# A change to a kernel

A Trainium2 kernel in raw Bass. Each change is traced through the code before it is run; then its result is given, and at the end why.

## The inputs

The reference program's inputs, by name, type and shape:

~~~text
L0_attn_hidden_states: float32 [4, 512, 256]
L0_attn_norm1_w: float32 [256]
L0_attn_in_proj_w: float32 [256, 1288]
L0_attn_conv_w: float32 [768, 4]
L0_attn_conv_b: float32 [768]
L0_attn_dt_bias: float32 [8]
L0_attn_A_log: float32 [8]
L0_attn_D_param: float32 [8]
L0_attn_mixer_norm_w: float32 [512]
L0_attn_out_proj_w: float32 [512, 256]
L0_attn_norm2_w: float32 [256]
L0_attn_gate_w: float32 [256, 704]
L0_attn_up_w: float32 [256, 704]
L0_attn_down_w: float32 [704, 256]
L0_ffn_gate_w: float32 [256, 8]
L0_ffn_w1: float32 [8, 256, 896]
L0_ffn_w2: float32 [8, 896, 256]
L0_ffn_w3: float32 [8, 256, 896]
~~~

## The kernel

This version passes the check below. Parts that the changes do not touch are left out, as marked.

~~~python
from contextlib import ExitStack
import numpy as np
import concourse.bass as bass
from concourse import mybir
P = 128
SEQS, SEQ = 4, 512
TOKENS = SEQS * SEQ
CH = SEQ // P
D = 256
KD = D // P
INNER = 512
HEADS, HD = 8, 64
STATE = 128
CONV = INNER + 2 * STATE
CB = CONV // P
TAPS = 4
PROJ = 2 * INNER + 2 * STATE + HEADS
INTER = 704
JB = -(-INTER // P)
REST = INTER - (JB - 1) * P
assert 2 * REST == P
E, TOP = 8, 2
# ... lines 23 to 29 stand in the diff
EXPERT = 2 * KD * M + MB * D
EARLY = 2
assert EARLY % 2 == 0 and E % 2 == 0 and TILES % 2 == 1
LN_EPS, RMS_EPS = 1e-5, 1e-6
SERIES = 8
LEAST = -3.0e38
F32 = mybir.dt.float32
I32 = mybir.dt.int32
ALU = mybir.AluOpType
ACT = mybir.ActivationFunctionType
AX = mybir.AxisListType.X
C_ID, C_UPTO, C_AFTER, C_BEFORE, C_ONES = 0, P, 2 * P, 3 * P, 4 * P
C_RANK = 5 * P
C_FULL = C_RANK + E
C_TILE = C_FULL + LIST + 1
C_ROW = C_TILE + TILES
# ... lines 46 to 52 stand in the diff
V_DTB = V_CB + CB
V_ALOG = V_DTB + HEADS
V_D = V_ALOG + HEADS
N_VEC = V_D + HEADS
def constants():
    c = np.zeros((P, N_CONST), np.float32)
    r = np.arange(P)
    c[:, C_ID:C_ID + P] = np.eye(P)
    c[:, C_UPTO:C_UPTO + P] = r[:, None] <= r[None, :]
    c[:, C_AFTER:C_AFTER + P] = r[:, None] > r[None, :]
    c[:, C_BEFORE:C_BEFORE + P] = r[:, None] < r[None, :]
# ... lines 64 to 70 stand in the diff
    c[:, C_POW:C_POW + 4] = -0.5
    return c
class Steps:
    def __init__(self, eng, sem, length):
        self.eng, self.sem, self.length = eng, sem, length
    def start(self, n):
        self.n, self.k = n, 0
    def then(self, ins):
        self.k += 1
        assert self.k <= self.length
        ins.then_inc(self.sem, 1)
        self.eng.wait_ge(self.sem, self.n * self.length + self.k)
    def end(self):
        assert self.k == self.length, (self.k, self.length)
def nth(n, per, k):
    return n * per + (k + 1)
def build(nc, hidden, vecs, consts, in_proj, out_proj, gate_w, up_w, down_w,
          router_w, w1, w2, w3, out):
    xn_rows = nc.dram_tensor("xn_rows", [TOKENS + P, D], F32).ap()
    cum_rows = nc.dram_tensor("cum_rows", [SEQS * CH * HEADS, P], F32).ap()
    ctx = ExitStack()
    with ctx:
        def sem(name):
            return ctx.enter_context(nc.semaphore(name))
        COLS = 53200
        big = ctx.enter_context(nc.sbuf_tensor("big", [P, COLS], F32))
        at = [0]
        def cols(*shape):
            n = int(np.prod(shape))
            a = at[0]
            at[0] += n
            assert at[0] <= COLS, at[0]
            v = big[:, a:a + n]
            if len(shape) == 2:
                v = v.rearrange("p (a b) -> p a b", b=shape[1])
            if len(shape) == 3:
                v = v.rearrange("p (a b c) -> p a b c", b=shape[1], c=shape[2])
            return v
# ... lines 109 to 130 left out
        st = cols(INNER)
        ab = cols(D)
        junk_y = cols(INNER)
        SOON = at[0] // EXPERT
        wgate = cols(KD, INTER - REST)
        wup = cols(KD, INTER - REST)
        wlast = cols(KD, P)
        wdown = cols(JB, D)
        x = cols(SEQS * CH, D)
        h1 = cols(CH, D)
        h2T = cols(KD, SEQ)
        sg = cols(2, SEQ)
        hid = cols(JB, SEQ)
        xn = cols(CH, D)
        xnT = cols(2 * KD, P)
        junk_h = cols(D)
        dec = (cols(3, CH, HEADS), cols(3, CH, HEADS))
        dtx, dta, dtu, dtd, dtr, dts, dts2, dtq, dtp, dtl, dA = (cols(CH, HEADS) for _ in range(11))
        dtv = (cols(CH, HEADS), cols(CH, HEADS))
        st6 = cols(CH, 6)
        mv = tuple(cols(CH, 2) for _ in range(SEQS))
        rs = tuple(cols(CH) for _ in range(SEQS))
        ve, rr, t4a, t4b, ssy, ry, vy, ssh, rh, vh, ve2, rs2 = (cols(CH) for _ in range(12))
        st6b = cols(CH, 6)
        mv2 = cols(CH, 2)
        cums = cols(CH, HEADS)
        cumT = cols(P)
        late_end = at[0]
        at[0] = (EARLY + 1) * EXPERT
        hot_token = tuple(cols(CH * TOP, E * LIST) for _ in range(SEQS))
        hot_weight = tuple(cols(CH * TOP, E * LIST) for _ in range(SEQS))
        hot_slot = tuple(cols(CH * TOP, P) for _ in range(SEQS))
        lists = cols(2 * P)
        upto_q = cols(CH * TOP, LIST + 1)
        is_q = cols(CH * TOP, LIST)
# ... lines 166 to 172 stand in the diff
        xg = cols(2, KD * P)
        xT = cols(KD, P)
        sa = cols(2, HALF)
        ha = cols(MB, P)
        hTs = cols(2, MB * P)
        ys = cols(D)
        full = cols(E, LIST)
        at[0] = max(at[0], late_end)
        cst = cols(N_CONST)
        vec = cols(N_VEC)
        wr = cols(KD, E)
        aneg = cols(HEADS)
        lg, req, rsc, rq, sel, rpos = (cols(CH, E) for _ in range(6))
        picked = tuple(cols(CH, TOP, E) for _ in range(SEQS))
        picked_pos = cols(CH, TOP, E)
        rmx, rmx2, rm1, rm2, rd, re_, rden = (cols(CH) for _ in range(7))
        slotf = tuple(cols(CH, TOP) for _ in range(SEQS))
        token = cols(CH, TOP)
# ... lines 191 to 202 stand in the diff
        wts = cols(TILES)
        gidx = cols(2).bitcast(I32)
        sidx = cols(1).bitcast(I32)
        ident = cst[:, C_ID:C_ID + P]
        tri_upto = cst[:, C_UPTO:C_UPTO + P]
        tri_after = cst[:, C_AFTER:C_AFTER + P]
        tri_before = cst[:, C_BEFORE:C_BEFORE + P]
        ones = cst[:, C_ONES:C_ONES + P]
        def expert_cols(e, off, n):
            return big[:, bass.ds(e * EXPERT + off, n)]
        ps = ctx.enter_context(nc.psum_tensor("ps", [P, 8 * 512], F32))
        def bank(k, n=1):
            return ps[:, k * 512:(k + n) * 512]
        STREAM = 3
        TURN0, TURN1, DIAG, STATES, MISC = 3, 4, 5, 6, 7
        M_DT, M_CUM, M_LG = D, D + 3 * CH * HEADS, 2 * D - CH * E
        PROJ_AT, MLP_AT = (0, 6, 16, 41), (26, 51, 66, 81)
        def xbc_bank(n, j):
            return (PROJ_AT[n] + j) % STREAM
        def z_bank(n, t):
            return (PROJ_AT[n] + CB + t) % STREAM if n > 0 else (DIAG, STATES)[t % 2]
        def gate_bank(n, j):
            return (MLP_AT[n] + 2 * j) % STREAM
        def up_bank(n, j):
            return (MLP_AT[n] + 2 * j + (1 if j < JB - 1 else 0)) % STREAM
        def down_bank(n, t):
            return (MLP_AT[n] + 2 * JB - 1 + t) % STREAM
        small_in, win_in, wout_in, wout_scaled, rest_in, x_first, x_rest = map(sem, ("small_in", "win_in", "wout_in", "wout_scaled", "rest_in", "x_first", "x_rest"))
        early_in, expert_in, zeroed, pads_out = map(sem, ("early_in", "expert_in", "zeroed", "pads_out"))
        aneg_exp, aneg_ready, run_zero, pad_zero = map(sem, ("aneg_exp", "aneg_ready", "run_zero", "pad_zero"))
        ln1_var, ln1_r, h_ready, hT_ps, hT0_taken, hT1_taken = map(sem, ("ln1_var", "ln1_r", "h_ready", "hT_ps", "hT0_taken", "hT1_taken"))
        dt_ps, dt_taken, dt_abs, dt_exp, dA_ready, dec_ps, dec_taken = map(sem, ("dt_ps", "dt_taken", "dt_abs", "dt_exp", "dA_ready", "dec_ps", "dec_taken"))
        xbc_ps, tap_done, conv_taken, xc_ready = map(sem, ("xbc_ps", "tap_done", "conv_taken", "xc_ready"))
        z_ps, z_taken = map(sem, ("z_ps", "z_taken"))
        xs_ps, xs_taken, bg_ps, bt_taken, gm_ready = map(sem, ("xs_ps", "xs_taken", "bg_ps", "bt_taken", "gm_ready"))
# ... lines 238 to 247 left out
        weighed, place_ready, hot_ready, hot_placed, lists_ps, lists_taken, chosen_ready, erow_ready, recT_ps, ids_ready = map(sem, ("weighed", "place_ready", "hot_ready", "hot_placed", "lists_ps", "lists_taken", "chosen_ready", "erow_ready", "recT_ps", "ids_ready"))
# ... lines 249 to 252 left out
        ln1_step, dt_step, conv_step, s_step, a_step, ln2_step, route_step, half_step, table_step = map(sem, ("ln1_step", "dt_step", "conv_step", "s_step", "a_step", "ln2_step", "route_step", "half_step", "table_step"))
# ... lines 254 to 258 left out
        def _(sp):
            xv = hidden.rearrange("(t p) d -> p t d", p=P)
            sp.dma_start(x[:, 0:CH, :], xv[:, 0:CH, :]).then_inc(x_first, 16)
            sp.dma_start(cst, consts).then_inc(small_in, 16)
            sp.dma_start(vec, vecs).then_inc(small_in, 16)
            sp.dma_start(win, in_proj.rearrange("(k p) n -> p k n", p=P)).then_inc(win_in, 16)
            sp.dma_start(wout, out_proj.rearrange("(k p) n -> p k n", p=P)).then_inc(wout_in, 16)
            sp.dma_start(x[:, CH:, :], xv[:, CH:, :]).then_inc(x_rest, 16)
            for w, full_part, half_part in ((gate_w, wgate, 0), (up_w, wup, REST)):
                w = w.rearrange("(k p) n -> p k n", p=P)
                sp.dma_start(full_part, w[:, :, 0:INTER - REST]).then_inc(rest_in, 16)
                sp.dma_start(wlast[:, :, half_part:half_part + REST], w[:, :, INTER - REST:INTER]).then_inc(rest_in, 16)
            sp.dma_start(wdown[:, 0:JB - 1, :], down_w[0:(JB - 1) * P, :].rearrange("(k p) n -> p k n", p=P)).then_inc(rest_in, 16)
            sp.dma_start(wdown[P - REST:P, JB - 1, :], down_w[(JB - 1) * P:INTER, :]).then_inc(rest_in, 16)
            sp.dma_start(wr, router_w.rearrange("(k p) n -> p k n", p=P)).then_inc(rest_in, 16)
            sp.wait_ge(zeroed, 1)
            sp.dma_start(xn_rows[TOKENS:, :], zero).then_inc(pads_out, 16)
            sp.dma_start(out[TOKENS:, :], zero).then_inc(pads_out, 16)
            def load_expert(e, done):
                a = e * EXPERT
                for w, off in ((w1, 0), (w3, KD * M)):
                    sp.dma_start(big[:, a + off:a + off + KD * M].rearrange("p (k n) -> p k n", k=KD),
                                 w[e].rearrange("(k p) n -> p k n", p=P)).then_inc(done, 16)
                sp.dma_start(big[:, a + 2 * KD * M:a + EXPERT].rearrange("p (k n) -> p k n", k=MB),
                             w2[e].rearrange("(k p) n -> p k n", p=P)).then_inc(done, 16)
            def load_next(e):
                if e > EARLY:
                    sp.wait_ge(expert_in, 48 * (e - EARLY))
                load_expert(e, expert_in)
            def spread(n):
                rows = cum_rows[n * CH * HEADS:(n + 1) * CH * HEADS, :]
                sp.wait_ge(cumT_taken, n + 1)
                sp.dma_start(rows, cumT[0:CH * HEADS, :]).then_inc(cum_out, 16)
                sp.wait_ge(cum_out, 16 * (n + 1))
                if n >= 2:
                    sp.wait_ge(y_ps, nth(n - 2, CH, CH - 1))
                for c in range(CH):
                    sp.dma_start(em[n % 2][:, c, :].unsqueeze(1),
                                 rows[c * HEADS:(c + 1) * HEADS, :].rearrange("(o h) l -> o (h l)", o=1).unsqueeze(0).to_broadcast([P, 1, HEADS * P])).then_inc(cum_in[c], 16)
            x1_rows = out[0:TOKENS, :].rearrange("(t p) d -> p t d", p=P)
            xn_tiles = xn_rows[0:TOKENS, :].rearrange("(t p) d -> p t d", p=P)
            def store_x1(n):
                q = slice(n * CH, (n + 1) * CH)
                sp.wait_ge(down_taken, nth(n, CH, CH - 1))
                sp.dma_start(x1_rows[:, q, :], x[:, q, :]).then_inc(x1_out, 16)
            def store_xn(n):
                sp.wait_ge(xn_ready, n + 1 if n < SEQS - 1 else SEQS + 1)
                sp.dma_start(xn_tiles[:, n * CH:(n + 1) * CH, :], xn).then_inc(xn_out, 16)
            spread(0)
            spread(1)
            spread(2)
            store_x1(0)
            spread(3)
            store_xn(0)
            store_x1(1)
            store_xn(1)
            sp.wait_ge(y4_ready, nth(2, CH, CH - 1))
            sp.wait_ge(pads_out, 32)
            for e in range(EARLY):
                load_expert(e, early_in)
            store_x1(2)
            store_xn(2)
            sp.wait_ge(o_taken, SEQS * CH)
            sp.wait_ge(ssy_ready, SEQS * CH)
            load_next(EARLY)
            store_x1(3)
            store_xn(3)
            sp.wait_ge(x1_out, 16 * SEQS)
            sp.wait_ge(xn_out, 16 * SEQS)
# ... lines 328 to 333 stand in the diff
        def _(pe):
            mm = nc.tensor.matmul
            def transposed(out_ap, in_ap, n=P):
                return nc.tensor.transpose(out_ap, in_ap, ident[0:n, 0:n])
            def hT_(n):
                pe.wait_ge(h_ready, n + 1)
                if n == 1:
                    pe.wait_ge(xs_taken, 1)
                    pe.wait_ge(gm_ready, 1)
                elif n > 1:
                    pe.wait_ge(bt_taken, n)
                    pe.wait_ge(yT_taken, nth(n - 2, CH, 2))
                for k in range(KD):
                    for t in range(CH):
                        last = transposed(bank(TURN0 + k)[:, t * P:(t + 1) * P], h[:, t, k * P:(k + 1) * P])
                    last.then_inc(hT_ps, 1)
            def dt_(n):
                if n == 0:
                    pe.wait_ge(win_in, 16)
                pe.wait_ge(hT0_taken, n + 1)
                pe.wait_ge(hT1_taken, n + 1)
                if n == 1:
                    pe.wait_ge(dec_taken, 1)
                elif n > 1:
                    pe.wait_ge(o_taken, nth(n - 2, CH, 2))
                for t in range(CH):
                    to = M_DT + t * HEADS
                    for k in range(KD):
                        last = mm(bank(MISC)[:, to:to + HEADS], hT[:, k, t * P:(t + 1) * P],
                                  win[:, k, PROJ - HEADS:PROJ], start=(k == 0), stop=(k == KD - 1))
                last.then_inc(dt_ps, 1)
            def dec_(n):
                pe.wait_ge(dA_ready, n + 1)
                pe.wait_ge(dt_taken, n + 1)
                if n > 1:
# ... lines 369 to 433 left out
            def diag(n, c):
# ... lines 435 to 440 left out
                for hh in range(HEADS):
                    last = mm(bank(DIAG)[:, hh * HD:(hh + 1) * HD], em[n % 2][:, c, hh * P:(hh + 1) * P],
# ... lines 443 to 550 left out
            def half_logits(part):
# ... lines 552 to 555 left out
                for t in range(ts.start, ts.stop):
                    for k in range(KD):
                        last = mm(bank(DIAG)[:, t * E:(t + 1) * E], h2T[:, k, t * P:(t + 1) * P], wr[:, k, :],
# ... lines 559 to 573 left out
            def choose():
                pe.wait_ge(lists_taken, 1)
                pe.wait_ge(chosen_ready, 1)
                pe.wait_ge(pos_taken, SEQS + 1)
                for i in range(2):
                    last = mm(bank(MISC)[:, i * TILES:(i + 1) * TILES], lists[:, i * P:(i + 1) * P], chosen, start=True, stop=True)
# ... lines 580 to 624 left out
            def keep_warm(bk, times):
                for _ in range(times):
                    mm(bank(bk)[:, 0:D], ident, cst[:, 0:D], start=True, stop=True)
            pe.wait_ge(small_in, 32)
            keep_warm(MISC, WARM_START)
# ... lines 630 to 789 left out
            keep_warm(DIAG, WARM_LAST)
            h2T_(3)
            xnT_(2, 0)
            mlp_gate(3, 0)
            mlp_up(3, 0)
            logits(2, 0)
            xnT_(2, 1)
            mlp_gate(3, 1)
            mlp_up(3, 1)
            logits(2, 1)
            for j in range(2, JB - 1):
                mlp_gate(3, j)
                mlp_up(3, j)
            positions(2)
            mlp_gate(3, JB - 1)
            for t in range(CH):
                mlp_down(3, t)
            turn_half(0)
            half_logits(0)
            place_(0, 0)
            place_(0, 1)
            place_(0, 2)
            place_(0, 3)
            turn_half(1)
            half_logits(1)
            place_(1, 0)
            place_(1, 1)
            place_(1, 2)
            place_(1, 3)
            positions(3, HALVES[0][1])
            place_(2, 0)
            place_(2, 1)
            place_(2, 2)
            place_(2, 3)
            positions(4, HALVES[1][1])
            place_(3, 0)
            place_(3, 1)
# ... lines 827 to 836 stand in the diff
                    last = transposed(bank(6)[:, k * P:(k + 1) * P], xg[:, half, k * P:(k + 1) * P])
                last.then_inc(xT_ps, 1)
            def expert_of(i):
                return pe.value_load(erow[0:1, bass.ds(i, 1)], min_val=0, max_val=E - 1)
            def up(e, off, bk, done):
                for k in range(KD):
                    for n in range(2):
                        last = mm(bank(bk + n)[:, 0:HALF], xT[:, k, :], expert_cols(e, off + k * M + n * HALF, HALF),
                                  start=(k == 0), stop=(k == KD - 1))
                last.then_inc(done, 1)
            def down(i, half, e, first=False):
                if isinstance(i, int) and i == TILES - 1:
                    pe.wait_ge(eT0_taken, 1)
                    pe.wait_ge(eT1_taken, 1)
                else:
                    pe.wait_ge(hT_turned, i + 1)
                if not first:
                    pe.wait_ge(yd_taken, i)
                for j in range(MB):
                    last = mm(bank(7)[:, 0:D], hTs[:, half, j * P:(j + 1) * P], expert_cols(e, 2 * KD * M + j * D, D),
                              start=(j == 0), stop=(j == MB - 1))
                last.then_inc(yd_ps, 1)
            def tile(pair, half, prev, nxt, second=False):
                i = pair * 2 + half
                e = expert_of(i)
                if prev:
                    e_down = expert_of(i - 1)
                pe.wait_ge(xT_taken, i + 1)
                if prev:
                    pe.wait_ge(a_taken, i)
                up(e, 0, 0, a_ps)
                if prev:
                    pe.wait_ge(b_taken, i)
                up(e, KD * M, 2, b_ps)
                if nxt:
# ... lines 872 to 881 left out
            with pe.Fori(E // 2, TILES // 2) as pair:
                for half in range(2):
                    tile(pair, half, True, True)
            tile(TILES // 2, 0, True, False)
            e_last = expert_of(TILES - 1)
            pe.wait_ge(b_taken, TILES)
# ... lines 888 to 890 left out
            down(TILES - 1, 0, e_last)
        @block.scalar
        def _(act):
# ... lines 894 to 974 left out
            def half_logits_copy(part):
# ... lines 976 to 978 left out
                A(lg[:, ts, :].rearrange("p a b -> p (a b)"), bank(DIAG)[:, ts.start * E:ts.stop * E], ACT.Copy).then_inc(lg_taken, 1)
# ... lines 980 to 1164 left out
            half_copy(0)
            half_logits_copy(0)
            half_exp(0)
            half_copy(1)
            half_logits_copy(1)
            half_exp(1)
            lists_copy()
            def xT_copy(i):
                act.wait_ge(xT_ps, i + 1)
                A(xT.rearrange("p k n -> p (k n)"), bank(6)[:, 0:D], ACT.Copy).then_inc(xT_taken, 1)
            def tile(i, prev, nxt):
                act.wait_ge(a_ps, i + 1)
                if prev:
                    act.wait_ge(b_taken, i)
                A(sa, bank(0, 2).rearrange("p (a b) -> p a b", a=2)[:, :, 0:HALF], ACT.Silu).then_inc(a_taken, 1)
                if nxt:
                    xT_copy(i + 1)
            xT_copy(0)
            tile(0, False, True)
            with act.Fori(1, TILES - 1) as i:
                tile(i, True, True)
            tile(TILES - 1, True, False)
            act.wait_ge(eT_ps, 1)
            A(hTs[:, 0, 4 * P:], bank(5)[:, 0:(MB - 4) * P], ACT.Copy).then_inc(eT1_taken, 1)
        @block.vector
        def _(v):
            V = nc.vector
            idle = cols(8)
            def pass_wait(k):
                V.memset(idle[:, k:k + 1], 0.0)
            ln1 = Steps(v, ln1_step, 2)
            dts_ = Steps(v, dt_step, 6 + SERIES)
            conv = Steps(v, conv_step, TAPS - 2)
            top_ = Steps(v, top_step, 11)
            weigh_ = Steps(v, weigh_step, 2)
# ... lines 1200 to 1206 stand in the diff
                ln1.start(n)
                for t in range(CH):
                    last = V.bn_stats(st6[:, t, :], x[:, n * CH + t, :])
                ln1.then(last)
                for t in range(CH):
                    last = V.bn_aggr(mv[n][:, t, :], st6[:, t, :])
                ln1.then(last)
                ln1.end()
                V.tensor_scalar_add(ve, mv[n][:, :, 1], LN_EPS).then_inc(ln1_var, 1)
            def ln1_h(n):
                v.wait_ge(ln1_r, n + 1)
                for t in range(CH):
                    last = V.tensor_scalar(h[:, t, :], x[:, n * CH + t, :],
                                           mv[n][:, t, 0:1], rr[:, t:t + 1], ALU.subtract, ALU.mult)
                last.then_inc(h_ready, 1)
            def hT1(n):
                v.wait_ge(hT_ps, nth(n, 2, 1))
                V.tensor_scalar(hT[:, 1, :], bank(TURN1), vec[:, V_N1 + 1:V_N1 + 2], None, ALU.mult).then_inc(hT1_taken, 1)
            def dt_abs_(n):
                v.wait_ge(dt_ps, nth(n, 1, 0))
                V.tensor_tensor(dtx, bank(MISC)[:, M_DT:M_DT + CH * HEADS].rearrange("p (a b) -> p a b", b=HEADS),
                                vec[:, V_DTB:V_DTB + HEADS].unsqueeze(1).to_broadcast([P, CH, HEADS]), ALU.add).then_inc(dt_taken, 1)
                v.wait_ge(dt_taken, nth(n, 1, 0))
                V.scalar_tensor_tensor(dta, dtx, -1.0, dtx, ALU.mult, ALU.max).then_inc(dt_abs, 1)
            def dt_softplus(n):
                dts_.start(n)
                v.wait_ge(dt_exp, nth(n, 1, 0))
                dts_.then(V.tensor_scalar_add(dtd, dtu, 2.0))
                dts_.then(V.reciprocal(dtr, dtd))
                dts_.then(V.tensor_tensor(dts, dtu, dtr, ALU.mult))
                dts_.then(V.tensor_tensor(dts2, dts, dts, ALU.mult))
                last = V.tensor_scalar(dtq, dts2, 1.0 / (2 * SERIES + 1), None, ALU.mult)
                for k in range(SERIES - 1, 0, -1):
                    dts_.then(last)
                    last = V.scalar_tensor_tensor(dtq, dtq, 1.0 / (2 * k + 1), dts2, ALU.add, ALU.mult)
                dts_.then(last)
                V.tensor_scalar(dtl, dtx, 0.0, None, ALU.max)
                dts_.then(V.scalar_tensor_tensor(dtp, dtq, 1.0, dts, ALU.add, ALU.mult))
                dts_.then(V.scalar_tensor_tensor(dtv[n % 2], dtp, 2.0, dtl, ALU.mult, ALU.add))
                dts_.end()
                V.tensor_tensor(dA, dtv[n % 2], aneg.unsqueeze(1).to_broadcast([P, CH, HEADS]), ALU.mult).then_inc(dA_ready, 1)
            def conv_taps(n, j):
                conv.start(n * CB + j)
                v.wait_ge(tap_done, nth(n, CB, j))
                for s in range(1, TAPS):
                    w = V_CW + j * TAPS + TAPS - 1 - s
                    last = V.scalar_tensor_tensor(xc[n % 2][:, j, s:SEQ], bank(xbc_bank(n, j))[:, 0:SEQ - s], vec[:, w:w + 1],
                                                  xc[n % 2][:, j, s:SEQ], ALU.mult, ALU.add)
# ... lines 1255 to 1260 left out
            def over_head(a, n=HD):
                return a.unsqueeze(2).to_broadcast([P, HEADS, n])
            def apart(n, c, part):
                v.wait_ge(cums_taken, n + 1)
                v.wait_ge(cum_in[c], 16 * (n + 1))
                for hh in range(part * HEADS // 2, (part + 1) * HEADS // 2):
                    q = slice(hh * P, (hh + 1) * P)
                    last = V.tensor_scalar(em[n % 2][:, c, q], em[n % 2][:, c, q], cums[:, c, hh:hh + 1], 0.0, ALU.subtract, ALU.min)
                last.then_inc(apart_ready, 1)
            def masked_G(n):
                v.wait_ge(bg_ps, n + 1)
                V.tensor_tensor(gm, bank(TURN1).rearrange("p (c l) -> p c l", c=CH),
                                tri_upto.unsqueeze(1).to_broadcast([P, CH, P]), ALU.mult).then_inc(gm_ready, 1)
            def scores(n, c):
                v.wait_ge(gm_ready, n + 1)
                v.wait_ge(decays, nth(n, CH, c))
                V.tensor_tensor(heads(em[n % 2][:, c, :]), heads(em[n % 2][:, c, :]),
                                gm[:, c, :].unsqueeze(1).to_broadcast([P, HEADS, P]), ALU.mult).then_inc(em_ready, 1)
# ... lines 1279 to 1286 left out
            def y_(n, c):
# ... lines 1288 to 1291 left out
                V.tensor_tensor(yz, bank(DIAG), sz[n % 2][:, c, :], ALU.mult).then_inc(y_taken, 1)
                v.wait_ge(y_taken, nth(n, CH, c))
                v.wait_ge(y3_ready, nth(n, CH, c))
                V.tensor_tensor(yb[:, c % 2, :], yb[:, c % 2, :], yz, ALU.add).then_inc(y4_ready, 1)
            def state(n, c):
# ... lines 1297 to 1299 left out
                else:
                    v.wait_ge(s_step, nth(n, CH - 2, c - 1))
                    V.tensor_tensor(st, st, bank(STATES), ALU.add).then_inc(s_taken, 1)
            def h1_(n, c):
                xt = x[:, n * CH + c, :]
                V.tensor_scalar(ab, xt, mv[n][:, c, 0:1], rs[n][:, c:c + 1], ALU.subtract, ALU.mult).then_inc(a_step, 1)
# ... lines 1306 to 1308 left out
                V.scalar_tensor_tensor(h1[:, c, :], bank(MISC)[:, 0:D], ry[:, c:c + 1], ab, ALU.mult, ALU.add).then_inc(o_taken, 1)
                v.wait_ge(o_taken, nth(n, CH, c))
                V.tensor_tensor(xt, xt, h1[:, c, :], ALU.add).then_inc(xh_ready, 1)
# ... lines 1312 to 1328 left out
            def xn_(n, ts=ALL, seq=None):
# ... lines 1330 to 1333 left out
                for t in range(ts.start, ts.stop):
                    last = V.tensor_scalar(xn[:, t, :], x[:, seq * CH + t, :],
                                           mv2[:, t, 0:1], rs2[:, t:t + 1], ALU.subtract, ALU.mult)
                last.then_inc(xn_ready, 1)
            def over_e(a, ts):
                return a[:, ts].unsqueeze(2).to_broadcast([P, ts.stop - ts.start, E])
            def over_t(a, ts):
                return a.unsqueeze(1).to_broadcast([P, ts.stop - ts.start, E])
            def pick(p, most, o, m, ts):
                top_.then(V.tensor_tensor(req[:, ts, :], p[:, ts, :], over_e(most, ts), ALU.is_equal))
                top_.then(V.tensor_tensor(rsc[:, ts, :], req[:, ts, :], over_t(cst[:, C_RANK:C_RANK + E], ts), ALU.mult))
                top_.then(V.tensor_reduce(m[:, ts], rsc[:, ts, :], AX, ALU.max))
                top_.then(V.tensor_tensor(o, rsc[:, ts, :], over_e(m, ts), ALU.is_equal))
            def route_pick(n, ts=ALL, seq=None):
# ... lines 1348 to 1350 left out
                top_.then(V.tensor_reduce(rmx[:, ts], lg[:, ts, :], AX, ALU.max))
                pick(lg, rmx, picked[seq][:, ts, 0, :], rm1, ts)
            def route_next(n, ts=ALL, seq=None):
                seq = n if seq is None else seq
                o1, o2 = (picked[seq][:, ts, k, :] for k in range(TOP))
                top_.then(V.scalar_tensor_tensor(rq[:, ts, :], o1, LEAST, lg[:, ts, :], ALU.mult, ALU.add))
                top_.then(V.tensor_reduce(rmx2[:, ts], rq[:, ts, :], AX, ALU.max))
# ... lines 1358 to 1361 left out
                V.tensor_tensor(sel[:, ts, :], o1, o2, ALU.add).then_inc(sel_ready, 1)
            def route_weigh(n, ts=ALL):
# ... lines 1364 to 1366 left out
                V.tensor_tensor(rd[:, ts], rmx2[:, ts], rmx[:, ts], ALU.subtract).then_inc(route_d, 1)
            def route_rec(n, ts=ALL, seq=None):
# ... lines 1369 to 1371 left out
                weigh_.then(V.tensor_scalar(rden[:, ts], re_[:, ts], 1.0, None, ALU.add))
# ... lines 1373 to 1375 left out
            def route_slots(n, ts=ALL, seq=None, steps=rt_):
# ... lines 1377 to 1379 left out
                for t in range(ts.start, ts.stop):
                    at_ = M_CUM + t * E
                    V.tensor_tensor(rpos[:, t, :], bank(MISC)[:, at_:at_ + E], run, ALU.add)
                    last = V.tensor_tensor(run, run, bank(MISC)[:, at_ + CH * E:at_ + (CH + 1) * E], ALU.add)
# ... lines 1384 to 1387 left out
                steps.then(V.tensor_tensor(picked_pos[:, ts, :, :], picked[seq][:, ts, :, :],
                                           rpos[:, ts, :].unsqueeze(2).to_broadcast([P, ts.stop - ts.start, TOP, E]), ALU.mult))
                steps.then(V.tensor_reduce(slotf[seq][:, ts, :], picked_pos[:, ts, :, :], AX, ALU.add))
# ... lines 1391 to 1393 left out
            def route_place(n, ts=ALL, seq=None):
# ... lines 1395 to 1397 left out
                firsts = cst[:, C_FULL:C_FULL + LIST + 1].unsqueeze(1).to_broadcast([P, m, LIST + 1])
# ... lines 1399 to 1401 left out
                hot_.then(V.tensor_tensor(upto_q[:, q, :], entries(slotf[seq], ts).unsqueeze(2).to_broadcast([P, m, LIST + 1]), firsts, ALU.is_ge))
                hot_.then(V.tensor_reduce(q1[:, q], upto_q[:, q, :], AX, ALU.add))
                V.scalar_tensor_tensor(entries(place[seq], ts), q1[:, q], -float(P), entries(slotf[seq], ts), ALU.mult, ALU.add).then_inc(place_ready, 1)
            def route_block(n, ts=ALL, seq=None):
                seq = n if seq is None else seq
                m = (ts.stop - ts.start) * TOP
                q = slice(ts.start * TOP, ts.stop * TOP)
                at_ = C_TOKEN + seq * CH
                V.tensor_tensor(is_q[:, q, :], upto_q[:, q, 0:LIST], upto_q[:, q, 1:LIST + 1], ALU.subtract)
                v.wait_ge(place_ready, n + 1)
                hot_.then(V.tensor_tensor(token[:, ts, :], cst[:, at_ + ts.start:at_ + ts.stop].unsqueeze(2).to_broadcast([P, m // TOP, TOP]),
                                          place[seq][:, ts, :], ALU.subtract))
                V.tensor_tensor(token_q[:, q, :], is_q[:, q, :], entries(token, ts).unsqueeze(2).to_broadcast([P, m, LIST]), ALU.mult)
                v.wait_ge(weighed, n + 1)
                hot_.then(V.tensor_tensor(weight_q[:, q, :], is_q[:, q, :], entries(weight[seq], ts).unsqueeze(2).to_broadcast([P, m, LIST]), ALU.mult))
                hot_.end()
            def route_list(n, i, ts=ALL, seq=None):
                seq = n if seq is None else seq
                m = (ts.stop - ts.start) * TOP
                q = slice(ts.start * TOP, ts.stop * TOP)
                v.wait_ge(hot_step, 4 * (n + 1))
                V.tensor_tensor((hot_token, hot_weight)[i][seq][:, q, :].rearrange("p k (e i) -> p k e i", e=E),
                                picked[seq][:, ts, :, :].rearrange("p t k e -> p (t k) e").unsqueeze(3).to_broadcast([P, m, E, LIST]),
                                (token_q, weight_q)[i][:, q, :].unsqueeze(2).to_broadcast([P, m, E, LIST]),
                                ALU.mult).then_inc(hot_ready, 1)
            def slots(n, ts=ALL, seq=None):
                seq = n if seq is None else seq
                m = (ts.stop - ts.start) * TOP
                q = slice(ts.start * TOP, ts.stop * TOP)
                v.wait_ge(place_ready, n + 1)
                V.tensor_tensor(hot_slot[seq][:, q, :], cst[:, C_SLOT:C_SLOT + P].unsqueeze(1).to_broadcast([P, m, P]),
                                entries(place[seq], ts).unsqueeze(2).to_broadcast([P, m, P]), ALU.is_equal).then_inc(hot_placed, 1)
            def table():
                v.wait_ge(pos_taken, SEQS + 1)
                tab.start(0)
                tab.then(V.tensor_tensor(full, run.unsqueeze(2).to_broadcast([P, E, LIST]),
                                         cst[:, C_FULL:C_FULL + LIST].unsqueeze(1).to_broadcast([P, E, LIST]), ALU.is_gt))
# ... lines 1439 to 1453 stand in the diff
                v.wait_ge(down_ps, nth(n, CH, t))
                V.tensor_tensor(xt, xt, bank(down_bank(n, t))[:, 0:D], ALU.add).then_inc(down_taken, 1)
                v.wait_ge(down_taken, nth(n, CH, t))
                V.bn_stats(st6b[:, t, :], xt).then_inc(ln2_step, 1)
            def ln2_stats(n, ts=ALL, bns=CH, before=0):
                v.wait_ge(ln2_step, n * (CH + 1) + bns + before)
                for t in range(ts.start, ts.stop):
                    last = V.bn_aggr(mv2[:, t, :], st6b[:, t, :])
                last.then_inc(ln2_step, 1)
                v.wait_ge(ln2_step, n * (CH + 1) + bns + before + 1)
                V.tensor_scalar_add(ve2[:, ts], mv2[:, ts, 1], LN_EPS).then_inc(ln2_var, 1)
            V.memset(zero, 0.0).then_inc(zeroed, 1)
            V.memset(run, 0.0).then_inc(run_zero, 1)
            V.memset(hid[0:P - REST, JB - 1, :], 0.0).then_inc(pad_zero, 1)
            V.memset(wdown[0:P - REST, JB - 1, :], 0.0).then_inc(pad_zero, 1)
            v.wait_ge(run_zero, 1)
            v.wait_ge(x_first, 16)
            ln1_stats(0)
            v.wait_ge(aneg_exp, 1)
            V.tensor_scalar(aneg, aneg, -1.0, None, ALU.mult).then_inc(aneg_ready, 1)
            v.wait_ge(aneg_ready, 1)
            ln1_h(0)
            hT1(0)
            dt_abs_(0)
            dt_softplus(0)
            conv_taps(0, 0)
            conv_taps(0, 1)
            conv_taps(0, 2)
            ln1_stats(1)
            conv_taps(0, 3)
            apart(0, 0, 0)
            apart(0, 0, 1)
            conv_taps(0, 4)
            conv_taps(0, 5)
            ln1_h(1)
# ... lines 1489 to 1659 left out
            route_block(0)
            slots(0)
            route_list(0, 0)
            route_list(0, 1)
            route_place(1)
            route_block(1)
            slots(1)
            route_list(1, 0)
            route_list(1, 1)
            route_place(2)
            route_block(2)
            slots(2)
            route_list(2, 0)
            route_list(2, 1)
            for part, (n, ts) in enumerate(HALVES):
                for t in range(ts.start, ts.stop):
                    add_mlp(3, t)
                    if t == CH - 2:
                        xn_(3, HALVES[0][1], 3)
                ln2_stats(3, ts, ts.stop, part)
            for n, ts in HALVES:
                if n < SEQS:
                    xn_(SEQS, HALVES[1][1], SEQS - 1)
                route_pick(n, ts, SEQS - 1)
                route_next(n, ts, SEQS - 1)
                route_weigh(n, ts)
                route_rec(n, ts, SEQS - 1)
                route_slots(n, ts, SEQS - 1, half_rt)
                route_place(n, ts, SEQS - 1)
                route_block(n, ts, SEQS - 1)
                slots(n, ts, SEQS - 1)
                route_list(n, 0, ts, SEQS - 1)
                route_list(n, 1, ts, SEQS - 1)
            table()
            v.wait_ge(recT_ps, 1)
# ... lines 1695 to 1700 stand in the diff
                    for c in range(P // SQ):
                        last = V.transpose(hTs[c * SQ:(c + 1) * SQ, half, :].rearrange("p (j t) -> p j t", j=MB)[:, :, q * SQ:(q + 1) * SQ],
                                           ha[q * SQ:(q + 1) * SQ, :, c * SQ:(c + 1) * SQ])
                last.then_inc(hT_turned, 1)
            def weigh(i, first=False):
                v.wait_ge(yd_ps, i + 1)
                if not first:
                    v.wait_ge(y_added, 16 * i)
                V.tensor_scalar(ys, bank(7)[:, 0:D], wts[:, bass.ds(i, 1)], None, ALU.mult).then_inc(yd_taken, 1)
            def tile(i, half, prev, second=False):
                v.wait_ge(b_ps, i + 1)
                v.wait_ge(a_taken, i + 1)
                if prev:
                    v.wait_ge(hT_turned, i)
                V.tensor_tensor(ha.rearrange("p a b -> p (a b)").rearrange("p (a b) -> p a b", a=2), sa,
                                bank(2, 2).rearrange("p (a b) -> p a b", a=2)[:, :, 0:HALF], ALU.mult).then_inc(b_taken, 1)
                if isinstance(i, int) and i == TILES - 1:
                    weigh(i - 1)
                    v.wait_ge(eT_ps, 1)
                    V.tensor_copy(hTs[:, 0, 0:4 * P], bank(4)).then_inc(eT0_taken, 1)
                    return
                turned(i, half)
                if prev:
                    weigh(i - 1, second)
            tile(0, 0, False)
            tile(1, 1, True, True)
            with v.Fori(1, TILES // 2) as pair:
                for half in range(2):
                    tile(pair * 2 + half, half, True)
            tile(TILES - 1, 0, True)
            weigh(TILES - 1)
        @block.gpsimd
        def _(g):
            G = nc.gpsimd
            idle = cols(8)
            def pass_wait(k):
                G.tensor_tensor(idle[:, k:k + 1], half[:, 0:1], half[:, 0:1], ALU.add)
            half = cst[:, C_POW:C_POW + 4]
            g_ln1 = Steps(g, pool_ln1, 4)
            def heads(a):
                return a.rearrange("p (h q) -> p h q", h=HEADS)
            def over_head(a, n=HD):
                return a.unsqueeze(2).to_broadcast([P, HEADS, n])
            def ln1_scale(n):
# ... lines 1745 to 1749 left out
                G.tensor_scalar(t4a, t4b, 1.0, RMS_EPS, ALU.mult, ALU.add).then_inc(pool_rh, 1)
# ... lines 1751 to 1762 left out
            def plus_x_D(n, c):
                g.wait_ge(xsd_ready, nth(n, CH, c))
                g.wait_ge(off_scaled, nth(n, CH - 1, c - 1))
                G.tensor_tensor(yb[:, c % 2, :], yb[:, c % 2, :], xsd[:, c % 2, :], ALU.add).then_inc(y2_ready, 1)
# ... lines 1767 to 1777 left out
            def scale_y(n, c):
                g.wait_ge(ssy_ready, nth(n, CH, c))
                G.tensor_scalar(vy[:, c:c + 1], ssy[:, c:c + 1], 1.0 / INNER, RMS_EPS, ALU.mult, ALU.add).then_inc(pool_ry, 1)
                g.wait_ge(pool_ry, nth(n, CH + 1, c))
                G.tensor_tensor(ry[:, c:c + 1], vy[:, c:c + 1], half[:, 0:1], ALU.pow).then_inc(ry_ready, 1)
            def scale_h(n):
                g.wait_ge(ssh_ready, nth(n, CH, CH - 1))
                G.tensor_scalar(vh, ssh, 1.0 / D, RMS_EPS, ALU.mult, ALU.add).then_inc(pool_ry, 1)
# ... lines 1786 to 1794 left out
            for k in range(4):
                last = G.tensor_tensor(wout[:, k, :], wout[:, k, :], vec[:, V_MN + k:V_MN + k + 1].to_broadcast([P, D]), ALU.mult)
# ... lines 1797 to 1843 left out
            def add_rows(i, first=False):
# ... lines 1845 to 1851 left out
                G.indirect_dma_start(out, bass.IndirectOffsetOnAxis(ap=sidx, axis=0), ys, None,
                                     compute_op=ALU.add, bounds_check=TOKENS + P - 1, oob_is_err=True).then_inc(y_added, 16)
            g.wait_ge(ids_ready, 1)
# ... lines 1855 to 1866 left out
            with g.Fori(0, TILES // 2 - 2) as pair:
# ... lines 1868 to 1873 left out
            for i in range(TILES - 4, TILES):
                add_rows(i)
            g.wait_ge(y_added, 16 * TILES)
_VECTORS = ("L0_attn_norm1_w", "L0_attn_mixer_norm_w", "L0_attn_norm2_w")
def kernel(**inputs):
    import concourse.bacc as bacc
    from concourse.bass_utils import run_bass_kernel_spmd
    a = {k: np.asarray(v) for k, v in inputs.items()}
    def down_partitions(v):
        return v.reshape(-1, P).T
    def all_partitions(v):
        return np.broadcast_to(v[None, :], (P, v.shape[0]))
    conv_w = a["L0_attn_conv_w"].reshape(CB, P, TAPS).transpose(1, 0, 2).reshape(P, CB * TAPS)
    vecs = np.concatenate(
# ... lines 1888 to 1897 left out
    arrays = {f"in_{k}": np.ascontiguousarray(v) for k, v in arrays.items()}
# ... lines 1899 to 1903 left out
    return np.asarray(r.results[0]["out_rows"])[:TOKENS].reshape(SEQS, SEQ, D)
~~~

## The check

Each version is built for the chip and then run in the instruction-level simulator with its race detector on. The run must end, and the outputs must be finite and agree with the reference within bounds. A version can fail by a data race, a semaphore race, a deadlock, NaN or inf, wrong values, a read of memory that it has not written, or a refusal by the build. The simulator fills memory that was never written with NaN and refuses most reads of bytes that still belong to an earlier tile.

## Change 1, to the kernel above

~~~diff
--- before.py
+++ after.py
@@ -23,7 +23,7 @@
 M = 896
 MB = M // P
 SQ = 32
-WARM_START, WARM_LAST, WARM_ROWS = 5, 8, 4
+WARM_START, WARM_LAST, WARM_ROWS = 5, 8, 8
 HALF = M // 2
 TILES = TOKENS * TOP // P + E - 1
 LIST = TOKENS // P
@@ -46,7 +46,9 @@
 C_TOKEN = C_ROW + 1
 C_POW = C_TOKEN + SEQS * CH
 C_SLOT = C_POW + 4
-N_CONST = C_SLOT + P
+C_MINE = C_SLOT + P
+C_FIRST = C_MINE + E
+N_CONST = C_FIRST + 1
 V_N1, V_MN, V_N2 = 0, KD, KD + 4
 V_CW = V_N2 + KD
 V_CB = V_CW + CB * TAPS
@@ -64,7 +66,9 @@
     c[:, C_ONES:C_ONES + P] = 1.0
     c[:, C_RANK:C_RANK + E] = E - np.arange(E)
     c[:, C_FULL:C_FULL + LIST + 1] = P * np.arange(LIST + 1)
-    c[:, C_TILE:C_TILE + TILES] = np.arange(TILES)
+    c[:, C_TILE:C_TILE + TILES] = np.arange(TILES)[None, :] - (r % LIST)[:, None]
+    c[:, C_MINE:C_MINE + E] = r[:, None] // LIST == np.arange(E)[None, :]
+    c[:, C_FIRST] = np.where(r % LIST == 0, -1, P * (r % LIST))
     c[:, C_ROW] = r
     c[:, C_TOKEN:C_TOKEN + SEQS * CH] = r[:, None] + P * np.arange(SEQS * CH) - TOKENS - P
     c[:, C_SLOT:C_SLOT + P] = np.arange(P) - P
@@ -166,7 +170,6 @@
         token_q = cols(CH * TOP, LIST)
         weight_q = cols(CH * TOP, LIST)
         ge_row = cols(TILES, E - 1)
-        gn_row = cols(TILES, E - 1)
         assert at[0] <= SOON * EXPERT
         at[0] = E * EXPERT
         moe_small = at[0]
@@ -191,12 +194,14 @@
         weight = tuple(cols(CH, TOP) for _ in range(SEQS))
         place = tuple(cols(CH, TOP) for _ in range(SEQS))
         q1 = cols(CH * TOP)
-        run = cols(E)
+        counts = cols(2, E)
+        run, starts = counts[:, 0, :], counts[:, 1, :]
+        counts_of = cols(2, E)
+        mine = cols(2)
+        used = cols(1)
         nt = cols(E)
         upto = cols(E)
         erowf = cols(TILES)
-        scolf = cols(TILES)
-        rowf = cols(TILES)
         chosen = cols(TILES)
         erow = cols(TILES).bitcast(I32)
         ids = cols(TILES).bitcast(I32)
@@ -328,6 +333,7 @@
             sp.wait_ge(lg_ps, SEQS + 1)
             for half in range(2):
                 sp.wait_ge(xg_in[half], 16)
+            sp.wait_ge(erow_ready, 1)
             for e in range(EARLY + 1, E):
                 load_next(e)
         @block.tensor
@@ -827,10 +833,10 @@
             place_(3, 2)
             place_(3, 3)
             choose()
+            pe.wait_ge(ids_ready, 1)
+            keep_warm(DIAG, WARM_ROWS)
             pe.wait_ge(erow_ready, 1)
-            pe.wait_ge(ids_ready, 1)
             pe.wait_ge(early_in, 48 * EARLY)
-            keep_warm(DIAG, WARM_ROWS)
             def xT_(pair, half):
                 pe.wait_ge(xg_in[half], 16 * (pair + 1))
                 for k in range(KD):
@@ -1200,7 +1206,7 @@
             rt_ = Steps(v, route_step, CH + 1)
             half_rt = Steps(v, half_step, CH // 2 + 1)
             hot_ = Steps(v, hot_step, 4)
-            tab = Steps(v, table_step, 9)
+            tab = Steps(v, table_step, 10)
             def ln1_stats(n):
                 if n == 1:
                     v.wait_ge(x_rest, 16)
@@ -1439,15 +1445,16 @@
                 tab.then(V.tensor_reduce(nt, full, AX, ALU.add))
                 tab.then(V.tensor_scalar(nt, nt, 1.0, None, ALU.max))
                 tab.then(V.tensor_tensor_scan(upto, ones[:, 0:E], nt, 0.0, ALU.mult, ALU.add))
-                tab.then(V.tensor_tensor(ge_row, upto[:, 0:E - 1].unsqueeze(1).to_broadcast([P, TILES, E - 1]),
-                                         cst[:, C_TILE:C_TILE + TILES].unsqueeze(2).to_broadcast([P, TILES, E - 1]), ALU.is_le))
-                V.tensor_tensor(gn_row, ge_row, nt[:, 0:E - 1].unsqueeze(1).to_broadcast([P, TILES, E - 1]), ALU.mult)
-                tab.then(V.tensor_reduce(erowf, ge_row, AX, ALU.add))
-                tab.then(V.tensor_reduce(scolf, gn_row, AX, ALU.add))
-                tab.then(V.scalar_tensor_tensor(rowf, erowf, float(LIST), cst[:, C_TILE:C_TILE + TILES], ALU.mult, ALU.add))
-                tab.then(V.tensor_tensor(rowf, rowf, scolf, ALU.subtract))
+                tab.then(V.tensor_tensor(starts, upto, nt, ALU.subtract))
+                tab.then(V.tensor_tensor(counts_of, counts, cst[:, C_MINE:C_MINE + E].unsqueeze(1).to_broadcast([P, 2, E]), ALU.mult))
+                tab.then(V.tensor_reduce(mine, counts_of, AX, ALU.add))
+                tab.then(V.tensor_scalar(used, mine[:, 0:1], cst[:, C_FIRST:C_FIRST + 1], None, ALU.is_gt))
+                V.tensor_scalar(chosen, cst[:, C_TILE:C_TILE + TILES], mine[:, 1:2], used, ALU.is_equal, ALU.mult).then_inc(chosen_ready, 1)
+            def experts():
+                tab.then(V.tensor_tensor(ge_row[0:1, :, :], upto[0:1, 0:E - 1].unsqueeze(1).to_broadcast([1, TILES, E - 1]),
+                                         cst[0:1, C_TILE:C_TILE + TILES].unsqueeze(2).to_broadcast([1, TILES, E - 1]), ALU.is_le))
+                tab.then(V.tensor_reduce(erowf[0:1, :], ge_row[0:1, :, :], AX, ALU.add))
                 tab.end()
-                V.tensor_scalar(chosen, rowf, cst[:, C_ROW:C_ROW + 1], None, ALU.is_equal).then_inc(chosen_ready, 1)
                 V.tensor_copy(erow[0:1, :], erowf[0:1, :]).then_inc(erow_ready, 1)
             def add_mlp(n, t):
                 xt = x[:, n * CH + t, :]
@@ -1695,6 +1702,7 @@
             V.tensor_scalar(ids, bank(MISC)[:, 0:TILES], cst[:, C_ROW:C_ROW + 1], float(TOKENS), ALU.add, ALU.add)
             V.tensor_copy(wts, bank(MISC)[:, TILES:2 * TILES]).then_inc(ids_ready, 1)
             v.wait_ge(ids_ready, 1)
+            experts()
             def turned(i, half):
                 v.wait_ge(b_taken, i + 1)
                 for q in range(P // SQ):
~~~

### Trace

1. Inventory of the diff, in order.
   - `WARM_ROWS` goes from 4 to 8.
   - Constants `C_MINE` (E columns) and `C_FIRST` (1 column) are appended, and `N_CONST` grows by 9.
   - `C_TILE` becomes tile index minus `r % LIST`; `C_MINE` and `C_FIRST` are filled.
   - `gn_row` is removed.
   - `run` becomes half of `counts`, with `starts` the other half; `counts_of`, `mine`, `used` are added; `scolf`, `rowf` go.
   - SP gains `sp.wait_ge(erow_ready, 1)` before experts 3 to 7 are loaded.
   - PE waits `ids_ready`, warms bank DIAG, and only then waits `erow_ready` and `early_in`.
   - `tab` has 10 steps instead of 9.
   - `table()` computes `chosen` a new way; `experts()` takes over `ge_row`, `erowf`, `erow`.
   - `experts()` is called after `v.wait_ge(ids_ready, 1)`.

2. Sizes. TOKENS is 2048, P is 128, so LIST is 16 and TILES is 32 + 7 = 39. E * LIST is 128, so each partition r stands for expert r // 16 and list r % 16. EXPERT is 2*2*896 + 7*256 = 5376. Columns in the tail change by 9 (constants) + 8 + 16 + 2 + 1 (new tiles) - 78 (two removed 39-column rows) = -42. The overlapped region loses `gn_row`. Space shrinks, so neither column assertion gets tighter.

3. Constants. `r[:, None] // LIST == np.arange(E)[None, :]` binds as (r // 16) == e, shape [128, 8], and becomes 0/1 in float32. `C_FIRST` is -1 for r % 16 == 0, otherwise 128 * (r % 16). `C_TILE` broadcasts [1, 39] minus [128, 1] to [128, 39]. Only `chosen` and `experts()` read it in the new printed code; `experts()` reads partition 0, where r % 16 = 0 and the row is still 0..38. Slices of `cst` cover C_FIRST because `cst` is `cols(N_CONST)`. The line that shapes the DRAM constant input is left out; `constants()` itself makes `N_CONST` columns.

4. Does the new `chosen` equal the old one? The old column i had a one at row e*16 + (i - starts_e). The new value at row r is (i - r%16 == starts of expert r//16) times `used`.
   - Take runs 300, 0, 130, ... : nt = 3, 1, 2; upto = 3, 4, 6; starts = 0, 3, 4.
   - Tile 0: row 0 matches, used since 300 > -1. Tile 2: row 2, 300 > 256. Tile 3: row 3 would match position, but 300 > 384 is false, so it is masked; row 16 matches with 0 > -1. Tile 5: row 33, 130 > 128.
   - An empty expert keeps its one tile because of -1, agreeing with the max against 1.
   - A run of 2048 uses k = 15, since 2048 > 1920.
   - Tail tile 38 past the total: all used flags fail, so the column is zero. The old one selected an empty list row or none.

5. Can a zero column harm the ids? `ids` is the matmul value + `C_ROW` + TOKENS, so a zero gives TOKENS + p, from 2048 to 2175, inside `bounds_check=TOKENS + P - 1`. An empty list row gives the same zero sum. The weight is 0. These are the pad rows, zeroed by SP.

6. Operations in `table()`, who writes first. `run` is memset as a slice of `counts`; `starts` is written entirely by `upto - nt`, after the scan's `tab.then` wait. `counts_of` reads both halves after the wait of step 5. `tensor_reduce(mine, counts_of, AX, ALU.add)` takes [128, 2, 8] to [128, 2]. `used` reads `mine[:, 0:1]` after step 7. `chosen` uses pointer scalars `mine[:, 1:2]` and `used`, both fp32, after the wait of step 8. The Trainium skill requires that two pointer scalars share a dtype and warns that a same-engine scalar read without a semaphore is stale; every link here has a `then`. All inputs start at partition 0, so no quadrant mismatch arises. Integers below 2^24 keep is_equal exact.

7. Step count. `table()`: full 1, nt 2, max 3, scan 4, starts 5, counts_of 6, mine 7, used 8. `experts()`: ge_row 9, erowf 10, then `tab.end()`. Length 10 and n = 0: waits for 1..10 match, and `tab` keeps its k between the two functions. `chosen` and the ids instructions do not touch `table_step`.

8. `ge_row` lies in the region from (EARLY+1)*EXPERT, column 16128, which experts 3 and up overwrite. Formerly the table was done before `ids_ready`, and thus before the gathers that SP observes by `xg_in`. Now `ge_row` is written and read after `ids_ready`, while the gathers may finish at once. Can the load of expert 3 land on it? SP now has `sp.wait_ge(erow_ready, 1)` before `load_next(3)`. `erow_ready` is raised by the copy, issued after `tab.then` waited on the reduce that reads `ge_row`. That closes it. Expert 2 ends at column 16128, below `ge_row`; experts 0 and 1 are lower still. `upto`, `nt`, `erowf`, `erow` are past E*EXPERT and not overwritten by loads.

9. Deadlock? `experts()` needs only `ids_ready`, raised by the preceding copy of `wts`. That needs `recT_ps` from `choose()`, which needs `chosen_ready`, now raised before `erow_ready`. PE reaches `wait_ge(erow_ready, 1)` with only warm matmuls ahead. SP's new wait precedes loads that nothing in this chain awaits. No cycle.

10. PE's moved warm-up writes bank 5. Could ACT's read of the half logits from DIAG still be open? That copy raises `lg_taken`; the vector queue consumes `lg` in `route_pick(n, ts, SEQS - 1)` for both halves before `table()` and `ids_ready`. The printed SP and PE lines do not show that wait (lines 1348 to 1350 are left out), but the DVE consumption of `lg` needs it and that code is unchanged. DVE's last MISC reads, `ids` and `wts`, concern bank 7, not 5. The next use of bank 5 is the final `eT` by PE itself. Warm matmuls read `ident` and `cst`, never rewritten. Going from 4 to 8 repeats adds only time; moving ahead of `early_in` drops nothing they read.

11. `erow`. Only partition 0 of `ge_row`, `erowf`, `erow` is written, and `erow[0:1, ...]` is all that `value_load` reads. PE's `erow_ready` wait still stands before the printed tile code. A [1, 39, 7] broadcast compares upto with 0..38, so the expert index is the old one, capped at 7 and within `max_val=E - 1`.

12. Weighing. No step leaves a fault. The riskiest new access is the late `ge_row` use inside the space of experts 3 and up; SP's `sp.wait_ge(erow_ready, 1)` closes it. Remaining doubt lies in left-out lines that might read removed names. The forecast is that the version passes.

Verdict before the run: it passes the check (chance of passing: 92 in 100).

### Result

The version passed the check.

## Why change 1 passed

A near version failed with a data race:

~~~text
RaceCondition: Single-core race (core 0)
WRITE(big) without proper synchronization with prior op READ(big) which is DVE instruction #763, but this WRITE is only synchronized with DVE instructions through #761. The current op is SDMA packets on HWDGE queue of SP (qSPDynamicHW) engines 0,1,2,3,4,5,6,7,8,9,10,11,12,13,14,15 (#59 on engine 0).
Prior Instruction I-4724 : DVE TensorReduce wait:S[table_step]>=9 out=[dt.float32@big_set+52507:[[53200, 1], [1, 39]]] in=[dt.float32@big_set+29192:[[53200, 1], [7, 39], [1, 7]]] op=AluOpType.add axis=AxisListType.X  update:S[table_step]++1
[cut]
~~~

From that version to this one:

~~~diff
--- before.py
+++ after.py
@@ -334,4 +334,5 @@
             for half in range(2):
                 sp.wait_ge(xg_in[half], 16)
+            sp.wait_ge(erow_ready, 1)
             for e in range(EARLY + 1, E):
                 load_next(e)
~~~

The place most easily broken is `ge_row`. It is allocated from column (EARLY+1)*EXPERT = 16128 upwards, and the loads of experts 3 to 7 write that space.

The change moves its write and its reduce into `experts()`, issued after `v.wait_ge(ids_ready, 1)`. The indirect gathers need only `ids_ready`, so SP's older waits on `xg_in` no longer cover these two DVE instructions.

The near version lacks only `sp.wait_ge(erow_ready, 1)`. Its message names the pair: an SP write against the DVE TensorReduce with `wait:S[table_step]>=9`, reading `big` at 29192 as 39 by 7. That is `tensor_reduce(erowf[0:1, :], ge_row[0:1, :, :], AX, ALU.add)`. Column 29192 lies in expert 5 (26880 to 32255). The write was ordered with DVE only through #761, likely the `wts` copy that raises `ids_ready`; the reduce is #763.

With the line, SP waits for the `erow` copy, which DVE issues only after `tab.then` has waited for the reduce to complete. Before the change, the table's waits finished the `ge_row` reads before `chosen_ready`, hence before the gathers.

The deciding rule comes from code and message: a wait covers only what precedes its increment. A chip run of the near version is not run.

The trace in hindsight. The forecast was right. Step 8 decided it: it found `ge_row` in the space of the later experts, saw that `xg_in` no longer covered it, and named the SP wait. The message's `table_step` >= 9 also confirms step 7's count.

Step 4 is false in "all used flags fail": row 0 always has flag 1, since `C_FIRST` is -1 there; the flags of rows matching a tail tile are 0.

Steps 5, 9 and 10 leaned partly on left-out lines: the list contents, the increment of `recT_ps` and the `lg_taken` wait. The pass settles these for the simulator: no deadlock, no race and no wrong value was reported.

To carry over. When work on a scratch buffer moves past a semaphore that guarded reuse of its space, check that the overwriting DMA waits on an increment that proves the last read complete, not on the older chain.
